# DLRM forward: by-hand row fetches moved to the last field pair, MLP rounds run ahead of the pair loop, and a re-tiled final pair with filler matmuls

A Trainium2 kernel in raw Bass, reviewed for correctness before it was run.

## The reference

~~~python
import numpy as np
import jax
import jax.numpy as jnp
def _softmax(x, axis=-1):
    return jax.nn.softmax(x, axis=axis)
def _gelu(x):
    return jax.nn.gelu(x, approximate=True)
def _silu(x):
    return jax.nn.silu(x)
def _sigmoid(x):
    return jax.nn.sigmoid(x)
def _layernorm(x, axis=-1, eps=1e-05):
    m = jnp.mean(x, axis=axis, keepdims=True)
    v = jnp.var(x, axis=axis, keepdims=True)
    return (x - m) / jnp.sqrt(v + eps)
def _scatter_add(tgt, idx, src, axis=0):
    return tgt.at[idx].add(src)
def _segment_sum(src, seg, n):
    return jax.ops.segment_sum(src, seg, n)
kernel_name = 'mk_rec_standalone_d1_rec_r8_3bae86'
def setup_inputs(seed: int=0):
    np.random.seed(seed)
    _w = jnp.asarray
    def _rec_inputs():
        import jax
        import jax.numpy as jnp
        _rk = jax.random.key(seed)
        r_dense_features = -0.00338568 + 1.0005 * jax.random.normal(jax.random.fold_in(_rk, 1), (2048, 13), jnp.float32)
        r_sparse_features = jnp.stack([jax.random.randint(jax.random.fold_in(jax.random.fold_in(_rk, 2), 0), (2048,), 2, 12500, jnp.int32), jax.random.randint(jax.random.fold_in(jax.random.fold_in(_rk, 2), 1), (2048,), 1, 99999, jnp.int32), jax.random.randint(jax.random.fold_in(jax.random.fold_in(_rk, 2), 2), (2048,), 0, 12500, jnp.int32), jax.random.randint(jax.random.fold_in(jax.random.fold_in(_rk, 2), 3), (2048,), 5, 12500, jnp.int32), jax.random.randint(jax.random.fold_in(jax.random.fold_in(_rk, 2), 4), (2048,), 20, 99993, jnp.int32), jax.random.randint(jax.random.fold_in(jax.random.fold_in(_rk, 2), 5), (2048,), 0, 99993, jnp.int32), jax.random.randint(jax.random.fold_in(jax.random.fold_in(_rk, 2), 6), (2048,), 2, 99999, jnp.int32), jax.random.randint(jax.random.fold_in(jax.random.fold_in(_rk, 2), 7), (2048,), 2, 99995, jnp.int32), jax.random.randint(jax.random.fold_in(jax.random.fold_in(_rk, 2), 8), (2048,), 0, 99999, jnp.int32), jax.random.randint(jax.random.fold_in(jax.random.fold_in(_rk, 2), 9), (2048,), 2, 99986, jnp.int32), jax.random.randint(jax.random.fold_in(jax.random.fold_in(_rk, 2), 10), (2048,), 4, 99999, jnp.int32), jax.random.randint(jax.random.fold_in(jax.random.fold_in(_rk, 2), 11), (2048,), 15, 99999, jnp.int32), jax.random.randint(jax.random.fold_in(jax.random.fold_in(_rk, 2), 12), (2048,), 0, 99989, jnp.int32), jax.random.randint(jax.random.fold_in(jax.random.fold_in(_rk, 2), 13), (2048,), 5, 99990, jnp.int32), jax.random.randint(jax.random.fold_in(jax.random.fold_in(_rk, 2), 14), (2048,), 2, 99996, jnp.int32), jax.random.randint(jax.random.fold_in(jax.random.fold_in(_rk, 2), 15), (2048,), 3, 99994, jnp.int32), jax.random.randint(jax.random.fold_in(jax.random.fold_in(_rk, 2), 16), (2048,), 0, 99998, jnp.int32), jax.random.randint(jax.random.fold_in(jax.random.fold_in(_rk, 2), 17), (2048,), 13, 99998, jnp.int32), jax.random.randint(jax.random.fold_in(jax.random.fold_in(_rk, 2), 18), (2048,), 10, 12498, jnp.int32), jax.random.randint(jax.random.fold_in(jax.random.fold_in(_rk, 2), 19), (2048,), 0, 99999, jnp.int32), jax.random.randint(jax.random.fold_in(jax.random.fold_in(_rk, 2), 20), (2048,), 0, 99995, jnp.int32), jax.random.randint(jax.random.fold_in(jax.random.fold_in(_rk, 2), 21), (2048,), 1, 99998, jnp.int32), jax.random.randint(jax.random.fold_in(jax.random.fold_in(_rk, 2), 22), (2048,), 1, 99997, jnp.int32), jax.random.randint(jax.random.fold_in(jax.random.fold_in(_rk, 2), 23), (2048,), 2, 99989, jnp.int32), jax.random.randint(jax.random.fold_in(jax.random.fold_in(_rk, 2), 24), (2048,), 6, 12500, jnp.int32), jax.random.randint(jax.random.fold_in(jax.random.fold_in(_rk, 2), 25), (2048,), 2, 99995, jnp.int32)], axis=1)
        return (r_dense_features, r_sparse_features)
    r_dense_features, r_sparse_features = _rec_inputs()
    def _L0_rec_setup():
        import jax, jax.numpy as jnp
        import numpy as np
        B = 2048
        NUM_DENSE = 13
        NUM_SPARSE = 26
        VOCAB = 12500
        EMB = 64
        MLP_DIMS = [512, 256, 64]
        TOP_OUT = 256
        TRIU_I, TRIU_J = np.triu_indices(NUM_SPARSE, k=1)
        key = jax.random.key(seed)
        ks = jax.random.split(key, 12)
        inp = {}
        inp['dense_features'] = jax.random.normal(ks[0], (B, NUM_DENSE), dtype=jnp.float32)
        inp['sparse_features'] = jax.random.randint(ks[1], (B, NUM_SPARSE), 0, VOCAB, dtype=jnp.int64)
        inp['tables'] = jax.random.normal(ks[2], (NUM_SPARSE, VOCAB, EMB), dtype=jnp.float32) * 0.01
        dims = [NUM_DENSE] + MLP_DIMS
        for li in range(3):
            fan_in = dims[li]
            inp[f'W{li}'] = jax.random.normal(ks[3 + li], (dims[li], dims[li + 1]), dtype=jnp.float32) / np.sqrt(fan_in)
            inp[f'b{li}'] = jnp.zeros((dims[li + 1],), dtype=jnp.float32)
        top_in = MLP_DIMS[-1] + NUM_SPARSE * (NUM_SPARSE - 1) // 2
        inp['Wt'] = jax.random.normal(ks[6], (top_in, TOP_OUT), dtype=jnp.float32) / np.sqrt(top_in)
        inp['bt'] = jnp.zeros((TOP_OUT,), dtype=jnp.float32)
        return inp
    _L0_rec_all = _L0_rec_setup()
    _L0_rec_in = {k: v for k, v in _L0_rec_all.items() if k in ('tables', 'W0', 'b0', 'W1', 'b1', 'W2', 'b2', 'Wt', 'bt')}
    del _L0_rec_all
    return {'r_dense_features': r_dense_features, 'r_sparse_features': r_sparse_features, 'L0_rec_tables': _L0_rec_in['tables'], 'L0_rec_W0': _L0_rec_in['W0'], 'L0_rec_b0': _L0_rec_in['b0'], 'L0_rec_W1': _L0_rec_in['W1'], 'L0_rec_b1': _L0_rec_in['b1'], 'L0_rec_W2': _L0_rec_in['W2'], 'L0_rec_b2': _L0_rec_in['b2'], 'L0_rec_Wt': _L0_rec_in['Wt'], 'L0_rec_bt': _L0_rec_in['bt']}
def reference(r_dense_features, r_sparse_features, L0_rec_tables, L0_rec_W0, L0_rec_b0, L0_rec_W1, L0_rec_b1, L0_rec_W2, L0_rec_b2, L0_rec_Wt, L0_rec_bt):
    import jax
    import jax.numpy as jnp
    def _L0_rec_ref(dense_features, sparse_features, tables, W0, b0, W1, b1, W2, b2, Wt, bt):
        import jax, jax.numpy as jnp
        import numpy as np
        B = 2048
        NUM_DENSE = 13
        NUM_SPARSE = 26
        VOCAB = 12500
        EMB = 64
        MLP_DIMS = [512, 256, 64]
        TOP_OUT = 256
        TRIU_I, TRIU_J = np.triu_indices(NUM_SPARSE, k=1)
        x = jax.nn.relu(dense_features @ W0 + b0)
        x = jax.nn.relu(x @ W1 + b1)
        dense_out = jax.nn.relu(x @ W2 + b2)
        emb = jax.vmap(lambda t, idx: t[idx], in_axes=(0, 1), out_axes=1)(tables, sparse_features)
        gram = jnp.einsum('bid,bjd->bij', emb, emb)
        interact = gram[:, TRIU_I, TRIU_J]
        features = jnp.concatenate([dense_out, interact], axis=1)
        return features @ Wt + bt
    y = _L0_rec_ref(r_dense_features, r_sparse_features, L0_rec_tables, L0_rec_W0, L0_rec_b0, L0_rec_W1, L0_rec_b1, L0_rec_W2, L0_rec_b2, L0_rec_Wt, L0_rec_bt)
    return y
_drawn_inputs = setup_inputs
def setup_inputs(seed=0):
    import zlib
    import numpy as np
    out = dict(_drawn_inputs(seed))
    spreads = {'L0_rec_b0': (0.0, 0.1),
     'L0_rec_b1': (0.0, 0.1),
     'L0_rec_b2': (0.0, 0.1),
     'L0_rec_bt': (0.0, 0.1)}
    factors = {'L0_rec_tables': 8.0}
    for name, (base, spread) in spreads.items():
        noise = np.random.default_rng([zlib.crc32(name.encode()), seed]).standard_normal(out[name].shape)
        drawn = base * np.exp(spread * noise) if base else spread * noise
        out[name] = jnp.asarray(drawn.astype(out[name].dtype))
    for name, factor in factors.items():
        out[name] = (out[name] * factor).astype(out[name].dtype)
    return out
~~~

## The kernel before

This version passed the check below.

~~~python
import concourse.bass as bass
from concourse import mybir
from contextlib import ExitStack
def bass_dlrm_forward(
    nc: bass.Bass,
    dense: bass.AP,
    sparse: bass.AP,
    tables: bass.AP,
    w0: bass.AP,
    b0: bass.AP,
    w1: bass.AP,
    b1: bass.AP,
    w2: bass.AP,
    b2: bass.AP,
    wt: bass.AP,
    bt: bass.AP,
    out: bass.AP,
):
    fp32 = mybir.dt.float32
    i32 = mybir.dt.int32
    u32 = mybir.dt.uint32
    ALU = mybir.AluOpType
    ACT = mybir.ActivationFunctionType
    P = 128
    B, ND = dense.shape
    F = sparse.shape[1]
    VOCAB, EMB = tables.shape[1], tables.shape[2]
    H0, H1, H2 = w0.shape[1], w1.shape[1], w2.shape[1]
    NO = wt.shape[1]
    US = 64
    NU = B // US
    NP = NU // 2
    PR = 3
    ROUNDS = NP // 2
    RS = 4 * US
    NK = F // 2
    FP = 32
    SQ = P // FP
    NG = US // SQ
    HG = NG // 2
    NS = F // SQ + 1
    CHUNKS = [range(0, 4), range(4, 8), range(8, 12), range(12, NK)]
    LAST = len(CHUNKS) - 1
    BY_HAND = [2, 4, 6, 8, 9, 11, 13, 15]
    HAND_K = 11
    LOADED = 32
    ROW = EMB * 4
    def gathered(m, c):
        return 2 * len([k for k in CHUNKS[c] if k != HAND_K or m not in BY_HAND])
    def all_gathered(m, c):
        return 16 * sum(gathered(i, c) for i in range(m % PR, m + 1, PR))
    def col(t, g):
        return SQ * t + g - 2
    def first_slot(g):
        return 0 if col(0, g) > 0 else 1
    sparse_v = sparse.rearrange("(h s t) f -> s h t f", h=2, t=NP)
    out_v = out.rearrange("(m t) o -> m t o", t=NP)
    dense_v = dense.rearrange("(m t) d -> m t d", t=NP)
    tables_v = tables.rearrange("f v e -> (f v) e")
    tables_bytes = tables.rearrange("f v e -> (f v e)").bitcast(mybir.dt.uint8)
    ctx = ExitStack()
    with ctx:
        def sb(name, shape, dt=fp32):
            return ctx.enter_context(nc.sbuf_tensor(name, shape, dt))
        def pb(name, shape, dt=fp32):
            return ctx.enter_context(nc.psum_tensor(name, shape, dt))
        def sem(name):
            return ctx.enter_context(nc.semaphore(name))
        ident = sb("ident", [P, P])
        raw_idx = sb("raw_idx", [P, 2, NP, F], i32)
        wrap = sb("wrap", [P, NU, NK])
        capped = sb("capped", [P, NU, NK])
        wrapped = sb("wrapped", [P, NU, NK])
        field_base = sb("field_base", [P, 1, NK], i32)
        by_hand = sb("by_hand", [P, len(BY_HAND), 2, EMB])
        hand_raw = sb("hand_raw", [NU, US, 2], i32)
        hand_wrap = sb("hand_wrap", [NU, US, 2])
        hand_capped = sb("hand_capped", [NU, US, 2])
        hand_wrapped = sb("hand_wrapped", [NU, US, 2])
        hand_row = sb("hand_row", [NU, US, 2])
        hand_off = sb("hand_off", [NU, 2 * US], u32)
        row_idx = sb("row_idx", [P, NU, NK], u32)
        emb = sb("emb", [P, PR, NK, 2, EMB])
        embT = sb("embT", [P, 2, US, FP])
        gram = sb("gram", [P, 2, NS, P])
        x_sb = sb("x_sb", [P, NP, ND])
        xT = sb("xT", [ND, NP, P])
        w0_sb = sb("w0_sb", [ND, H0])
        w1_sb = sb("w1_sb", [P, H0 // P, H1])
        w2_sb = sb("w2_sb", [P, H1 // P, H2])
        b0_sb = sb("b0_sb", [P, H0 // P])
        b1_sb = sb("b1_sb", [P, H1 // P])
        b2_sb = sb("b2_sb", [H2, 1])
        wd_sb = sb("wd_sb", [H2 + 1, NO])
        w_tri = sb("w_tri", [FP, F - 1, NO])
        w_gram = sb("w_gram", [P, NS, NO])
        h0 = sb("h0", [P, H0 // P, RS])
        h1 = sb("h1", [P, H1 // P, RS])
        h2 = sb("h2", [H2 + 1, RS])
        out_sb = sb("out_sb", [P, 2, NO])
        rowsT_ps = [pb(f"rowsT_ps_{i}", [P, 4, 2, US]) for i in range(2)]
        gram_ps = pb("gram_ps", [P, 2, HG, P])
        mlp_ps = [pb(f"mlp_ps{i}", [P, 512]) for i in range(2)]
        zeros_set = sem("zeros_set")
        ident_ready = sem("ident_ready")
        base_ready = sem("base_ready")
        idx_in = [sem("idx_in_first"), sem("idx_in_rest")]
        idx_step = sem("idx_step")
        idx_ready = sem("idx_ready")
        later_ready = sem("later_ready")
        hand_idx_in = sem("hand_idx_in")
        hand_idx_step = sem("hand_idx_step")
        hand_idx_ready = sem("hand_idx_ready")
        by_hand_in = [[sem(f"by_hand_in_{i}_{u}") for u in range(2)] for i in range(len(BY_HAND))]
        tri_zeroed = sem("tri_zeroed")
        consts_set = sem("consts_set")
        x_in = sem("x_in")
        xT_in_psum = sem("xT_in_psum")
        xT_ready = sem("xT_ready")
        mlp_w_in = sem("mlp_w_in")
        tri_in = sem("tri_in")
        w_top_in = sem("w_top_in")
        rows_in = [[sem(f"rows_in_{j}_{c}") for c in range(len(CHUNKS))] for j in range(PR)]
        rowsT_in_psum = [sem(f"rowsT_in_psum_{c}") for c in range(len(CHUNKS))]
        embT_ready = [sem(f"embT_ready_{c}") for c in range(len(CHUNKS))]
        gram_in_psum = sem("gram_in_psum")
        gram_ready = sem("gram_ready")
        gram_tail_dve = sem("gram_tail_dve")
        gram_tail_act = sem("gram_tail_act")
        l0_in_psum = sem("l0_in_psum")
        l1_in_psum = sem("l1_in_psum")
        l2_in_psum = sem("l2_in_psum")
        h0_ready = sem("h0_ready")
        h1_ready = sem("h1_ready")
        h2_ready = sem("h2_ready")
        top_in_psum = [sem(f"top_in_psum_{q}") for q in range(2)]
        out_ready = [sem(f"out_ready_{q}") for q in range(2)]
        stored = [sem(f"stored_{q}") for q in range(2)]
        FIRST = 4
        PARTS = [(0, FIRST), (FIRST, NU)]
        def tri_row(i):
            return H2 + i * (F - 1) - i * (i - 1) // 2
        def rowsT_evac(copy, c, m):
            ks = CHUNKS[c]
            return copy(embT[:, m % 2, :, 0:F].rearrange("p s (k x) -> p k x s", x=2)[:, ks.start:ks.stop],
                        rowsT_ps[c % 2][:, 0:len(ks)])
        BLOCKS = [(s, g) for s in range(SQ) for g in range(SQ)]
        DVE_BLOCKS, ACT_BLOCKS = BLOCKS[:8], BLOCKS[8:]
        LAST_PAIR = NP - 1
        def gram_evac(copy, blocks, m, half):
            by_quad = gram[:, m % 2, :, :].rearrange("p t (u a s) -> p t u a s", u=2, s=SQ)
            for s, g in blocks:
                t0 = first_slot(g)
                src = s * (F - 1) + col(t0, g) - 1
                last = copy(
                    by_quad[FP * g:FP * (g + 1), t0:NS, :, half * HG:(half + 1) * HG, s],
                    gram_ps[FP * s:FP * (s + 1), :, :, src:src + SQ * (NS - t0 - 1) + 1:SQ].rearrange(
                        "p u a t -> p t u a"))
            return last
        def fetch_rows(eng, u, m, first, stop):
            i, at = BY_HAND.index(m), u * NP + m
            for c0 in range(first, stop, LOADED):
                _, offs = nc.values_load_multi_w_load_instructions(
                    hand_off[at:at + 1, c0:c0 + LOADED], engines=[eng.engine], min_val=0,
                    max_val=(F * VOCAB - 1) * ROW,
                    skip_runtime_bounds_check_because="DVE has clamped the rows to their tables")
                for c, off in enumerate(offs, c0):
                    row = c % 2 * US + c // 2
                    eng.dma_start(by_hand[row:row + 1, i, u, :].bitcast(mybir.dt.uint8),
                                  tables_bytes[bass.ds(off, ROW)].rearrange("(a e) -> a e", a=1)
                                  ).then_inc(by_hand_in[i][u], 16)
        def wait_if_any(eng, semaphore, count):
            if not isinstance(count, int) or count > 0:
                eng.wait_ge(semaphore, count)
        block = ctx.enter_context(nc.Block())
        @block.sync
        def _(sp):
            sp.dma_start(raw_idx[0:US, :, 0:2, :], sparse_v[:, :, 0:2, :]).then_inc(idx_in[0], 16)
            for x in range(2):
                sp.dma_start(raw_idx[x * US:(x + 1) * US, :, 2:NP, :], sparse_v[:, :, 2:NP, :]).then_inc(
                    idx_in[1], 16)
            for h in range(2):
                sp.dma_start(hand_raw[h * NP:(h + 1) * NP, :, :], sparse_v[:, h, :, 2 * HAND_K:2 * HAND_K + 2].rearrange(
                    "s t x -> t s x")).then_inc(hand_idx_in, 16)
            sp.dma_start(w1_sb[:, :, :], w1.rearrange("(c p) n -> p c n", p=P)).then_inc(mlp_w_in, 16)
            sp.dma_start(w2_sb[:, :, :], w2.rearrange("(c p) n -> p c n", p=P)).then_inc(mlp_w_in, 16)
            sp.dma_start(wd_sb[0:H2, :], wt[0:H2, :]).then_inc(w_top_in, 16)
            sp.dma_start(wd_sb[H2:H2 + 1, :], bt.rearrange("(a n) -> a n", a=1)).then_inc(w_top_in, 16)
            sp.wait_ge(hand_idx_ready, 1)
            fetch_rows(sp, 0, BY_HAND[0], 0, P)
            sp.wait_ge(tri_zeroed, 1)
            for i in range(F - 1):
                n = F - 1 - i
                sp.dma_start(w_tri[i:i + 1, i:F - 1, :],
                             wt[tri_row(i):tri_row(i) + n, :].rearrange("(a j) n -> a j n", a=1)).then_inc(tri_in, 16)
            sp.wait_ge(tri_in, 16 * (F - 1))
            for g in range(SQ):
                t0 = first_slot(g)
                sp.dma_start(w_gram[FP * g:FP * (g + 1), t0:NS, :],
                             w_tri[:, col(t0, g) - 1:F - 1:SQ, :]).then_inc(w_top_in, 16)
            for m in BY_HAND[1:]:
                fetch_rows(sp, 0, m, 0, P)
            for q in range(2):
                sp.wait_ge(stored[q], 16 * ROUNDS)
        @block.gpsimd
        def _(pool):
            for x in range(2):
                nc.gpsimd.iota(field_base[x * US:(x + 1) * US, 0, :], pattern=[[2 * VOCAB, NK]],
                               base=x * VOCAB, channel_multiplier=0).then_inc(base_ready, 1)
            pool.wait_ge(base_ready, 2)
            pool.wait_ge(zeros_set, 1)
            nc.gpsimd.affine_select(out=ident[:, :], in_=ident[:, :], pattern=[[-1, P]], base=0,
                                    channel_multiplier=1, compare_op=ALU.not_equal, fill=1.0).then_inc(ident_ready, 1)
            def gather(m):
                wait_if_any(pool, rowsT_in_psum[LAST], m + 1 - PR)
                if m == FIRST // 2:
                    pool.wait_ge(later_ready, 1)
                nc.gpsimd.nop(nofuse=True)
                for c, ks in enumerate(CHUNKS):
                    for k in ks:
                        if k == HAND_K and m in BY_HAND:
                            continue
                        for u in range(2):
                            nc.gpsimd.indirect_dma_start(
                                emb[:, m % PR, k, u, :], None, tables_v[:, :],
                                bass.IndirectOffsetOnAxis(ap=row_idx[:, 2 * m + u, k:k + 1], axis=0),
                            ).then_inc(rows_in[m % PR][c], 16)
            pool.wait_ge(idx_ready, 1)
            for m in range(NP):
                gather(m)
        @block.vector
        def _(dve):
            nc.vector.memset(ident[:, :], 0.0).then_inc(zeros_set, 1)
            nc.vector.memset(w_gram[:, 0, :], 0.0)
            steps = [0]
            for part, (u0, u1) in enumerate(PARTS):
                dve.wait_ge(idx_in[part], 32)
                halves = [(slice(x * US, (x + 1) * US),
                           raw_idx[x * US:(x + 1) * US, :, u0 // 2:u1 // 2, x:F:2].rearrange("s h t k -> s t h k"))
                          for x in range(2)]
                def by_unit(buf, rows):
                    return buf[rows, u0:u1, :].rearrange("s (t h) k -> s t h k", h=2)
                for rows, raw in halves:
                    nc.vector.tensor_scalar(by_unit(wrap, rows), raw, 0.0, float(VOCAB), ALU.is_lt, ALU.mult)
                    last = nc.vector.tensor_scalar(by_unit(capped, rows), raw, float(VOCAB - 1), None, ALU.min)
                last.then_inc(idx_step, 1)
                dve.wait_ge(idx_step, 2 * part + 1)
                nc.vector.tensor_tensor(wrapped[:, u0:u1, :], capped[:, u0:u1, :], wrap[:, u0:u1, :],
                                        ALU.add).then_inc(idx_step, 1)
                dve.wait_ge(idx_step, 2 * part + 2)
                if part == 0:
                    dve.wait_ge(base_ready, 2)
                dst = row_idx[:, u0:u1, :]
                nc.vector.scalar_tensor_tensor(
                    out=dst, in0=wrapped[:, u0:u1, :], scalar=0.0,
                    in1=field_base[:, :, :].to_broadcast([P, u1 - u0, NK]), op0=ALU.max,
                    op1=ALU.add).then_inc(idx_ready if part == 0 else later_ready, 1)
            dve.wait_ge(hand_idx_in, 32)
            nc.vector.tensor_scalar(hand_wrap[:, :, :], hand_raw[:, :, :], 0.0, float(VOCAB), ALU.is_lt, ALU.mult)
            nc.vector.tensor_scalar(hand_capped[:, :, :], hand_raw[:, :, :], float(VOCAB - 1), None,
                                    ALU.min).then_inc(hand_idx_step, 1)
            dve.wait_ge(hand_idx_step, 1)
            nc.vector.tensor_tensor(hand_wrapped[:, :, :], hand_capped[:, :, :], hand_wrap[:, :, :],
                                    ALU.add).then_inc(hand_idx_step, 1)
            dve.wait_ge(hand_idx_step, 2)
            for x in range(2):
                last = nc.vector.tensor_scalar(hand_row[:, :, x], hand_wrapped[:, :, x], 0.0,
                                               float((2 * HAND_K + x) * VOCAB), ALU.max, ALU.add)
            last.then_inc(hand_idx_step, 1)
            dve.wait_ge(hand_idx_step, 3)
            nc.vector.tensor_scalar(hand_off[:, :], hand_row[:, :, :].rearrange("n s x -> n (s x)"), float(ROW),
                                    None, ALU.mult).then_inc(hand_idx_ready, 1)
            nc.vector.memset(embT[:, :, :, F:FP], 0.0)
            nc.vector.memset(gram[:, :, 0, :], 0.0)
            nc.vector.memset(h2[H2:H2 + 1, :], 1.0).then_inc(consts_set, 1)
            nc.vector.memset(w_tri[:, :, :], 0.0).then_inc(tri_zeroed, 1)
            dve.wait_ge(consts_set, 1)
            def embT_evac(m):
                wait_if_any(dve, gram_in_psum, (m - 1) * 2)
                for c in range(len(CHUNKS)):
                    dve.wait_ge(rowsT_in_psum[c], m + 1)
                    rowsT_evac(nc.vector.tensor_copy, c, m).then_inc(embT_ready[c], 1)
            def gram_blocks(m, half):
                wait_if_any(dve, top_in_psum[m % 2], m // 2)
                dve.wait_ge(gram_in_psum, 2 * m + half + 1)
                if m < LAST_PAIR:
                    gram_evac(nc.vector.tensor_copy, BLOCKS, m, half).then_inc(gram_ready, 1)
                else:
                    gram_evac(nc.vector.tensor_copy, DVE_BLOCKS, m, half).then_inc(gram_tail_dve, 1)
            def relu(out, in_, bias):
                return nc.vector.tensor_scalar(out, in_, bias, 0.0, ALU.add, ALU.max)
            def l0_evac(r):
                for half in range(2):
                    dve.wait_ge(l0_in_psum, r * 2 + half + 1)
                    for m in range(2):
                        c = 2 * half + m
                        last = relu(h0[:, c, :], mlp_ps[half][:, m * RS:(m + 1) * RS], b0_sb[:, c:c + 1])
                last.then_inc(h0_ready, 1)
            def l1_evac(r):
                dve.wait_ge(l1_in_psum, r + 1)
                for m in range(2):
                    last = relu(h1[:, m, :], mlp_ps[0][:, m * RS:(m + 1) * RS], b1_sb[:, m:m + 1])
                last.then_inc(h1_ready, 1)
            def l2_evac(r):
                dve.wait_ge(l2_in_psum, r + 1)
                relu(h2[0:H2, :], mlp_ps[1][0:H2, 0:RS], b2_sb[:, 0:1]).then_inc(h2_ready, 1)
            def out_evac(m):
                q = m % 2
                dve.wait_ge(top_in_psum[q], m // 2 + 1)
                wait_if_any(dve, stored[q], m // 2 * 16)
                nc.vector.tensor_copy(out_sb[:, q, :], mlp_ps[q][:, 0:NO]).then_inc(out_ready[q], 1)
            def vector_round(r):
                embT_evac(2 * r)
                gram_blocks(2 * r, 0)
                if r > 0:
                    out_evac(2 * r - 1)
                gram_blocks(2 * r, 1)
                l0_evac(r)
                if r < ROUNDS - 1:
                    embT_evac(2 * r + 1)
                    gram_blocks(2 * r + 1, 0)
                    l1_evac(r)
                    gram_blocks(2 * r + 1, 1)
                    l2_evac(r)
                    out_evac(2 * r)
                else:
                    l1_evac(r)
                    l2_evac(r)
                    out_evac(2 * r)
                    embT_evac(2 * r + 1)
                    gram_blocks(2 * r + 1, 0)
                    gram_blocks(2 * r + 1, 1)
            dve.wait_ge(mlp_w_in, 96)
            for r in range(ROUNDS):
                vector_round(r)
            out_evac(LAST_PAIR)
        @block.scalar
        def _(act):
            act.dma_start(raw_idx[US:P, :, 0:2, :], sparse_v[:, :, 0:2, :]).then_inc(idx_in[0], 16)
            act.dma_start(x_sb[:, :, :], dense_v).then_inc(x_in, 16)
            act.dma_start(w0_sb[:, :], w0).then_inc(mlp_w_in, 16)
            with nc.allow_non_contiguous_dma(reason="bias columns"):
                act.dma_start(b0_sb[:, :], b0.rearrange("(c p) -> p c", p=P)).then_inc(mlp_w_in, 16)
                act.dma_start(b1_sb[:, :], b1.rearrange("(c p) -> p c", p=P)).then_inc(mlp_w_in, 16)
                act.dma_start(b2_sb[:, :], b2.rearrange("(p c) -> p c", c=1)).then_inc(mlp_w_in, 16)
            for i in range(4):
                act.wait_ge(xT_in_psum, i + 1)
                nc.scalar.copy(xT[:, 4 * i:4 * i + 4, :], rowsT_ps[i % 2][0:ND, :, :, :]).then_inc(xT_ready, 1)
            def store(m):
                act.wait_ge(out_ready[m % 2], m // 2 + 1)
                act.dma_start(out_v[:, m:m + 1, :], out_sb[:, m % 2:m % 2 + 1, :]).then_inc(stored[m % 2], 16)
            pieces = [(m, c0) for m in BY_HAND for c0 in range(0, P, LOADED)]
            act.wait_ge(hand_idx_ready, 1)
            for i, (m, c0) in enumerate(pieces):
                for done in range(LAST_PAIR):
                    if done * 7 // 3 + 6 == i:
                        store(done)
                fetch_rows(act, 1, m, c0, c0 + LOADED)
            for done in range(LAST_PAIR):
                if done * 7 // 3 + 6 >= len(pieces):
                    store(done)
            act.wait_ge(top_in_psum[LAST_PAIR % 2], LAST_PAIR // 2)
            for half in range(2):
                act.wait_ge(gram_in_psum, LAST_PAIR * 2 + half + 1)
                gram_evac(nc.scalar.copy, ACT_BLOCKS, LAST_PAIR, half).then_inc(gram_tail_act, 1)
            store(LAST_PAIR)
        @block.tensor
        def _(pe):
            pe.wait_ge(ident_ready, 1)
            pe.wait_ge(x_in, 16)
            for t in range(NP):
                i, u = t // 4, t % 4
                if u == 0 and i >= 2:
                    pe.wait_ge(xT_ready, i - 1)
                last = nc.tensor.transpose(rowsT_ps[i % 2][0:ND, u, :, :], x_sb[:, t, :], ident[:, :])
                if u == 3:
                    last.then_inc(xT_in_psum, 1)
            pe.wait_ge(xT_ready, 4)
            pe.wait_ge(mlp_w_in, 96)
            pe.wait_ge(consts_set, 1)
            def mlp_l0(r):
                for half in range(2):
                    wait_if_any(pe, out_ready[half], r)
                    nc.tensor.nop(nofuse=True)
                    for m in range(2):
                        c = 2 * half + m
                        last = nc.tensor.matmul(mlp_ps[half][:, m * RS:(m + 1) * RS], w0_sb[:, c * P:(c + 1) * P],
                                                xT[:, bass.ds(r * 2, 2), :], start=True, stop=True)
                    last.then_inc(l0_in_psum, 1)
            def mlp_l1(r):
                pe.wait_ge(h0_ready, r + 1)
                for m in range(2):
                    for c in range(H0 // P):
                        last = nc.tensor.matmul(mlp_ps[0][:, m * RS:(m + 1) * RS], w1_sb[:, c, m * P:(m + 1) * P],
                                                h0[:, c, :], start=(c == 0), stop=(c == H0 // P - 1))
                last.then_inc(l1_in_psum, 1)
            def mlp_l2(r):
                pe.wait_ge(h1_ready, r + 1)
                for c in range(H1 // P):
                    last = nc.tensor.matmul(mlp_ps[1][0:H2, 0:RS], w2_sb[:, c, :], h1[:, c, :],
                                            start=(c == 0), stop=(c == H1 // P - 1))
                last.then_inc(l2_in_psum, 1)
            def transposes(m):
                for c, ks in enumerate(CHUNKS):
                    pe.wait_ge(rows_in[m % PR][c], all_gathered(m, c))
                    own = HAND_K in ks and m in BY_HAND
                    if own:
                        for u in range(2):
                            pe.wait_ge(by_hand_in[BY_HAND.index(m)][u], 16 * P)
                    wait_if_any(pe, embT_ready[(c + 2) % 4], m if c < 2 else m + 1)
                    nc.tensor.nop(nofuse=True)
                    for k in ks:
                        rows = by_hand[:, BY_HAND.index(m), :, :] if own and k == HAND_K else emb[:, m % PR, k, :, :]
                        last = nc.tensor.transpose(rowsT_ps[c % 2][:, k - ks.start, :, :],
                                                   rows.rearrange("p u e -> p (u e)"), ident[:, :])
                    last.then_inc(rowsT_in_psum[c], 1)
            def gram_products(m, half):
                if m == LAST_PAIR and half == 1:
                    pe.wait_ge(gram_tail_dve, 1)
                    pe.wait_ge(gram_tail_act, 1)
                else:
                    wait_if_any(pe, gram_ready, 2 * m + half)
                pe.wait_ge(embT_ready[LAST], m + 1)
                nc.tensor.nop(nofuse=True)
                for a in range(HG):
                    for u in range(2):
                        at = (half * HG + a) * SQ
                        samples = embT[u * EMB:(u + 1) * EMB, m % 2, at:at + SQ, :]
                        last = nc.tensor.matmul(gram_ps[:, u, a, 0:SQ * (F - 1)], samples.rearrange("p s f -> p (s f)"),
                                                samples[:, :, 1:F], start=True, stop=True)
                last.then_inc(gram_in_psum, 1)
            def top(m):
                q = m % 2
                pe.wait_ge(h2_ready, m // 2 + 1)
                nc.tensor.matmul(mlp_ps[q][:, 0:NO], h2[:, q * P:(q + 1) * P], wd_sb[:, :], start=True, stop=False)
                if m == LAST_PAIR:
                    pe.wait_ge(gram_tail_dve, 2)
                    pe.wait_ge(gram_tail_act, 2)
                else:
                    pe.wait_ge(gram_ready, 2 * m + 2)
                for t in range(NS):
                    last = nc.tensor.matmul(mlp_ps[q][:, 0:NO], gram[:, q, t, :], w_gram[:, t, :],
                                            start=False, stop=(t == NS - 1))
                last.then_inc(top_in_psum[q], 1)
            def tensor_round(r):
                transposes(2 * r)
                gram_products(2 * r, 0)
                if r > 0:
                    top(2 * r - 1)
                gram_products(2 * r, 1)
                mlp_l0(r)
                if r < ROUNDS - 1:
                    transposes(2 * r + 1)
                    gram_products(2 * r + 1, 0)
                    mlp_l1(r)
                    gram_products(2 * r + 1, 1)
                    mlp_l2(r)
                    if r == 0:
                        pe.wait_ge(w_top_in, 96)
                        pe.wait_ge(tri_zeroed, 1)
                    top(2 * r)
                else:
                    mlp_l1(r)
                    mlp_l2(r)
                    top(2 * r)
                    transposes(2 * r + 1)
                    gram_products(2 * r + 1, 0)
                    gram_products(2 * r + 1, 1)
            for r in range(ROUNDS):
                tensor_round(r)
            top(LAST_PAIR)
_INS = ['r_dense_features', 'r_sparse_features', 'L0_rec_tables', 'L0_rec_W0', 'L0_rec_b0', 'L0_rec_W1',
        'L0_rec_b1', 'L0_rec_W2', 'L0_rec_b2', 'L0_rec_Wt', 'L0_rec_bt']
_OUTS = [((2048, 256), 'float32')]
def kernel(**inputs):
    import numpy as _np
    import concourse.bacc as _bacc
    from concourse import mybir as _mybir
    from concourse.bass_utils import run_bass_kernel_spmd as _run
    nc = _bacc.Bacc("TRN2", target_bir_lowering=False, num_devices=1)
    arrays, args = {}, []
    for name in _INS:
        a = _np.ascontiguousarray(inputs[name])
        arrays[f"in_{name}_dram"] = a
        args.append(nc.dram_tensor(f"in_{name}_dram", a.shape, _mybir.dt.from_np(a.dtype), kind="ExternalInput").ap())
    for i, (shape, dtype) in enumerate(_OUTS):
        dt = _mybir.dt.from_np(_np.dtype(dtype))
        args.append(nc.dram_tensor(f"out_{i}_dram", shape, dt, kind="ExternalOutput").ap())
    bass_dlrm_forward(nc, *args)
    r = _run(nc, [arrays], core_ids=[0])
    got = tuple(r.results[0][f"out_{i}_dram"] for i in range(len(_OUTS)))
    return got[0]
~~~

## The change

The change shortens the tail of the kernel. The last pair of units is gathered by halves of its samples, four fields to a transpose, so that the first half's gram products can start before the second half's rows arrive. The MLP rounds run one per pair ahead of the top layer, with `h2` keeping one slot per round, so they are off the critical path at the end. One more pair takes its `HAND_K` rows from the SP and ACT queues, and a few throwaway matmuls keep TensorE busy while the last rows land.

~~~diff
--- before.py
+++ after.py
@@ -40,12 +40,18 @@
     HG = NG // 2
     NS = F // SQ + 1
     CHUNKS = [range(0, 4), range(4, 8), range(8, 12), range(12, NK)]
     LAST = len(CHUNKS) - 1
-    BY_HAND = [2, 4, 6, 8, 9, 11, 13, 15]
-    HAND_K = 11
+    BY_HAND = [2, 4, 5, 7, 9, 10, 12, 14, 15]
+    HAND_K = NK - 1
     LOADED = 32
     ROW = EMB * 4
+    LAST_PAIR = NP - 1
+    LK = 2 * HAND_K // SQ
+    HS = US // 2
+    LAST_CHUNKS = [(0, 0, 4), (0, 4, LK), None, (1, 0, 4), (1, 4, 5), (1, 5, LK)]
+    HALF_DONE = [3, 6]
+    SPARE = [4, 3, 5]
     def gathered(m, c):
         return 2 * len([k for k in CHUNKS[c] if k != HAND_K or m not in BY_HAND])
     def all_gathered(m, c):
         return 16 * sum(gathered(i, c) for i in range(m % PR, m + 1, PR))
@@ -79,8 +85,14 @@
         hand_wrapped = sb("hand_wrapped", [NU, US, 2])
         hand_row = sb("hand_row", [NU, US, 2])
         hand_off = sb("hand_off", [NU, 2 * US], u32)
         row_idx = sb("row_idx", [P, NU, NK], u32)
+        last_raw = sb("last_raw", [P, 4, F], i32)
+        last_wrap = sb("last_wrap", [P, 4, LK])
+        last_capped = sb("last_capped", [P, 4, LK])
+        last_wrapped = sb("last_wrapped", [P, 4, LK])
+        last_row = sb("last_row", [P, 4, LK])
+        last_idx = sb("last_idx", [P, 4, LK], u32)
         emb = sb("emb", [P, PR, NK, 2, EMB])
         embT = sb("embT", [P, 2, US, FP])
         gram = sb("gram", [P, 2, NS, P])
         x_sb = sb("x_sb", [P, NP, ND])
@@ -95,9 +107,9 @@
         w_tri = sb("w_tri", [FP, F - 1, NO])
         w_gram = sb("w_gram", [P, NS, NO])
         h0 = sb("h0", [P, H0 // P, RS])
         h1 = sb("h1", [P, H1 // P, RS])
-        h2 = sb("h2", [H2 + 1, RS])
+        h2 = sb("h2", [H2 + 1, ROUNDS, RS])
         out_sb = sb("out_sb", [P, 2, NO])
         rowsT_ps = [pb(f"rowsT_ps_{i}", [P, 4, 2, US]) for i in range(2)]
         gram_ps = pb("gram_ps", [P, 2, HG, P])
         mlp_ps = [pb(f"mlp_ps{i}", [P, 512]) for i in range(2)]
@@ -107,8 +119,13 @@
         idx_in = [sem("idx_in_first"), sem("idx_in_rest")]
         idx_step = sem("idx_step")
         idx_ready = sem("idx_ready")
         later_ready = sem("later_ready")
+        last_idx_in = sem("last_idx_in")
+        last_idx_ready = sem("last_idx_ready")
+        last_rows_in = [sem(f"last_rows_in_{i}") for i in range(len(LAST_CHUNKS))]
+        last_rowsT_in_psum = sem("last_rowsT_in_psum")
+        last_embT_ready = sem("last_embT_ready")
         hand_idx_in = sem("hand_idx_in")
         hand_idx_step = sem("hand_idx_step")
         hand_idx_ready = sem("hand_idx_ready")
         by_hand_in = [[sem(f"by_hand_in_{i}_{u}") for u in range(2)] for i in range(len(BY_HAND))]
@@ -145,9 +162,16 @@
             return copy(embT[:, m % 2, :, 0:F].rearrange("p s (k x) -> p k x s", x=2)[:, ks.start:ks.stop],
                         rowsT_ps[c % 2][:, 0:len(ks)])
         BLOCKS = [(s, g) for s in range(SQ) for g in range(SQ)]
         DVE_BLOCKS, ACT_BLOCKS = BLOCKS[:8], BLOCKS[8:]
-        LAST_PAIR = NP - 1
+        def last_rowsT_evac(copy, i):
+            if LAST_CHUNKS[i] is None:
+                return copy(embT[:, LAST_PAIR % 2, :, 2 * HAND_K:F].rearrange("p s x -> p x s"),
+                            rowsT_ps[i % 2][:, 0, :, :])
+            half, k0, k1 = LAST_CHUNKS[i]
+            return copy(embT[:, LAST_PAIR % 2, half * HS:(half + 1) * HS, SQ * k0:SQ * k1].rearrange(
+                            "p s (k x) -> p k x s", x=SQ),
+                        rowsT_ps[i % 2][:, 0:k1 - k0].rearrange("p k y (x s) -> p k (y x) s", s=HS))
         def gram_evac(copy, blocks, m, half):
             by_quad = gram[:, m % 2, :, :].rearrange("p t (u a s) -> p t u a s", u=2, s=SQ)
             for s, g in blocks:
                 t0 = first_slot(g)
@@ -225,10 +249,23 @@
                                 emb[:, m % PR, k, u, :], None, tables_v[:, :],
                                 bass.IndirectOffsetOnAxis(ap=row_idx[:, 2 * m + u, k:k + 1], axis=0),
                             ).then_inc(rows_in[m % PR][c], 16)
             pool.wait_ge(idx_ready, 1)
-            for m in range(NP):
+            for m in range(LAST_PAIR):
                 gather(m)
+            pool.wait_ge(rowsT_in_psum[LAST], LAST_PAIR + 1 - PR)
+            pool.wait_ge(last_idx_ready, 1)
+            nc.gpsimd.nop(nofuse=True)
+            for i, chunk in enumerate(LAST_CHUNKS):
+                if chunk is None:
+                    continue
+                half, k0, k1 = chunk
+                for k in range(k0, k1):
+                    for u in range(2):
+                        nc.gpsimd.indirect_dma_start(
+                            emb[:, LAST_PAIR % PR, half * LK + k, u, :], None, tables_v[:, :],
+                            bass.IndirectOffsetOnAxis(ap=last_idx[:, half * 2 + u, k:k + 1], axis=0),
+                        ).then_inc(last_rows_in[i], 16)
         @block.vector
         def _(dve):
             nc.vector.memset(ident[:, :], 0.0).then_inc(zeros_set, 1)
             nc.vector.memset(w_gram[:, 0, :], 0.0)
@@ -271,9 +308,9 @@
             nc.vector.tensor_scalar(hand_off[:, :], hand_row[:, :, :].rearrange("n s x -> n (s x)"), float(ROW),
                                     None, ALU.mult).then_inc(hand_idx_ready, 1)
             nc.vector.memset(embT[:, :, :, F:FP], 0.0)
             nc.vector.memset(gram[:, :, 0, :], 0.0)
-            nc.vector.memset(h2[H2:H2 + 1, :], 1.0).then_inc(consts_set, 1)
+            nc.vector.memset(h2[H2:H2 + 1, :, :], 1.0).then_inc(consts_set, 1)
             nc.vector.memset(w_tri[:, :, :], 0.0).then_inc(tri_zeroed, 1)
             dve.wait_ge(consts_set, 1)
             def embT_evac(m):
                 wait_if_any(dve, gram_in_psum, (m - 1) * 2)
@@ -302,38 +339,61 @@
                     last = relu(h1[:, m, :], mlp_ps[0][:, m * RS:(m + 1) * RS], b1_sb[:, m:m + 1])
                 last.then_inc(h1_ready, 1)
             def l2_evac(r):
                 dve.wait_ge(l2_in_psum, r + 1)
-                relu(h2[0:H2, :], mlp_ps[1][0:H2, 0:RS], b2_sb[:, 0:1]).then_inc(h2_ready, 1)
+                relu(h2[0:H2, r, :], mlp_ps[1][0:H2, 0:RS], b2_sb[:, 0:1]).then_inc(h2_ready, 1)
             def out_evac(m):
                 q = m % 2
                 dve.wait_ge(top_in_psum[q], m // 2 + 1)
                 wait_if_any(dve, stored[q], m // 2 * 16)
                 nc.vector.tensor_copy(out_sb[:, q, :], mlp_ps[q][:, 0:NO]).then_inc(out_ready[q], 1)
-            def vector_round(r):
-                embT_evac(2 * r)
-                gram_blocks(2 * r, 0)
-                if r > 0:
-                    out_evac(2 * r - 1)
-                gram_blocks(2 * r, 1)
+            def mlp_evac(r):
                 l0_evac(r)
-                if r < ROUNDS - 1:
-                    embT_evac(2 * r + 1)
-                    gram_blocks(2 * r + 1, 0)
-                    l1_evac(r)
-                    gram_blocks(2 * r + 1, 1)
-                    l2_evac(r)
-                    out_evac(2 * r)
-                else:
-                    l1_evac(r)
-                    l2_evac(r)
-                    out_evac(2 * r)
-                    embT_evac(2 * r + 1)
-                    gram_blocks(2 * r + 1, 0)
-                    gram_blocks(2 * r + 1, 1)
+                l1_evac(r)
+                l2_evac(r)
+            def last_index():
+                dve.wait_ge(last_idx_in, 128)
+                for x in range(SQ):
+                    rows, raw = slice(x * HS, (x + 1) * HS), last_raw[x * HS:(x + 1) * HS, :, x:SQ * LK:SQ]
+                    nc.vector.tensor_scalar(last_wrap[rows], raw, 0.0, float(VOCAB), ALU.is_lt, ALU.mult)
+                    last = nc.vector.tensor_scalar(last_capped[rows], raw, float(VOCAB - 1), None, ALU.min)
+                last.then_inc(hand_idx_step, 1)
+                dve.wait_ge(hand_idx_step, 4)
+                nc.vector.tensor_tensor(last_wrapped[:, :, :], last_capped[:, :, :], last_wrap[:, :, :],
+                                        ALU.add).then_inc(hand_idx_step, 1)
+                dve.wait_ge(hand_idx_step, 5)
+                nc.vector.scalar_tensor_tensor(
+                    out=last_row[:, :, :], in0=last_wrapped[:, :, :], scalar=0.0,
+                    in1=field_base[:, :, 0:2 * LK:2].to_broadcast([P, 4, LK]), op0=ALU.max,
+                    op1=ALU.add).then_inc(hand_idx_step, 1)
+                dve.wait_ge(hand_idx_step, 6)
+                for x in range(SQ):
+                    rows = slice(x * HS, (x + 1) * HS)
+                    last = nc.vector.tensor_scalar(last_idx[rows], last_row[rows], float((x - x // 2) * VOCAB), None,
+                                                   ALU.add)
+                last.then_inc(last_idx_ready, 1)
             dve.wait_ge(mlp_w_in, 96)
-            for r in range(ROUNDS):
-                vector_round(r)
+            mlp_evac(0)
+            for m in range(LAST_PAIR):
+                embT_evac(m)
+                gram_blocks(m, 0)
+                if m > 0:
+                    out_evac(m - 1)
+                gram_blocks(m, 1)
+                if m + 1 < ROUNDS:
+                    mlp_evac(m + 1)
+                if m == 1:
+                    last_index()
+            dve.wait_ge(gram_in_psum, (LAST_PAIR - 1) * 2)
+            for i in range(HALF_DONE[0]):
+                dve.wait_ge(last_rowsT_in_psum, i + 1)
+                last_rowsT_evac(nc.vector.tensor_copy, i).then_inc(last_embT_ready, 1)
+            out_evac(LAST_PAIR - 1)
+            gram_blocks(LAST_PAIR, 0)
+            for i in range(HALF_DONE[0], HALF_DONE[1]):
+                dve.wait_ge(last_rowsT_in_psum, i + 1)
+                last_rowsT_evac(nc.vector.tensor_copy, i).then_inc(last_embT_ready, 1)
+            gram_blocks(LAST_PAIR, 1)
             out_evac(LAST_PAIR)
         @block.scalar
         def _(act):
             act.dma_start(raw_idx[US:P, :, 0:2, :], sparse_v[:, :, 0:2, :]).then_inc(idx_in[0], 16)
@@ -342,8 +402,12 @@
             with nc.allow_non_contiguous_dma(reason="bias columns"):
                 act.dma_start(b0_sb[:, :], b0.rearrange("(c p) -> p c", p=P)).then_inc(mlp_w_in, 16)
                 act.dma_start(b1_sb[:, :], b1.rearrange("(c p) -> p c", p=P)).then_inc(mlp_w_in, 16)
                 act.dma_start(b2_sb[:, :], b2.rearrange("(p c) -> p c", c=1)).then_inc(mlp_w_in, 16)
+            for x in range(SQ):
+                for a in range(2):
+                    act.dma_start(last_raw[x * HS:(x + 1) * HS, 2 * a:2 * a + 2, :],
+                                  sparse_v[a * HS:(a + 1) * HS, :, LAST_PAIR, :]).then_inc(last_idx_in, 16)
             for i in range(4):
                 act.wait_ge(xT_in_psum, i + 1)
                 nc.scalar.copy(xT[:, 4 * i:4 * i + 4, :], rowsT_ps[i % 2][0:ND, :, :, :]).then_inc(xT_ready, 1)
             def store(m):
@@ -352,13 +416,13 @@
             pieces = [(m, c0) for m in BY_HAND for c0 in range(0, P, LOADED)]
             act.wait_ge(hand_idx_ready, 1)
             for i, (m, c0) in enumerate(pieces):
                 for done in range(LAST_PAIR):
-                    if done * 7 // 3 + 6 == i:
+                    if done * 7 // 3 + 7 == i:
                         store(done)
                 fetch_rows(act, 1, m, c0, c0 + LOADED)
             for done in range(LAST_PAIR):
-                if done * 7 // 3 + 6 >= len(pieces):
+                if done * 7 // 3 + 7 >= len(pieces):
                     store(done)
             act.wait_ge(top_in_psum[LAST_PAIR % 2], LAST_PAIR // 2)
             for half in range(2):
                 act.wait_ge(gram_in_psum, LAST_PAIR * 2 + half + 1)
@@ -378,10 +442,11 @@
             pe.wait_ge(xT_ready, 4)
             pe.wait_ge(mlp_w_in, 96)
             pe.wait_ge(consts_set, 1)
             def mlp_l0(r):
+                wait_if_any(pe, h2_ready, r)
                 for half in range(2):
-                    wait_if_any(pe, out_ready[half], r)
+                    wait_if_any(pe, out_ready[half], (r - half) // 2)
                     nc.tensor.nop(nofuse=True)
                     for m in range(2):
                         c = 2 * half + m
                         last = nc.tensor.matmul(mlp_ps[half][:, m * RS:(m + 1) * RS], w0_sb[:, c * P:(c + 1) * P],
@@ -399,8 +464,30 @@
                 for c in range(H1 // P):
                     last = nc.tensor.matmul(mlp_ps[1][0:H2, 0:RS], w2_sb[:, c, :], h1[:, c, :],
                                             start=(c == 0), stop=(c == H1 // P - 1))
                 last.then_inc(l2_in_psum, 1)
+            def last_transposes(i):
+                if LAST_CHUNKS[i] is None:
+                    for u in range(2):
+                        pe.wait_ge(by_hand_in[BY_HAND.index(LAST_PAIR)][u], 16 * P)
+                    rows = [by_hand[:, BY_HAND.index(LAST_PAIR), :, :]]
+                else:
+                    half, k0, k1 = LAST_CHUNKS[i]
+                    pe.wait_ge(last_rows_in[i], 16 * 2 * (k1 - k0))
+                    rows = [emb[:, LAST_PAIR % PR, half * LK + k, :, :] for k in range(k0, k1)]
+                if i < 2:
+                    pe.wait_ge(embT_ready[i + 2], LAST_PAIR)
+                else:
+                    pe.wait_ge(last_embT_ready, i - 1)
+                nc.tensor.nop(nofuse=True)
+                for n, row in enumerate(rows):
+                    last = nc.tensor.transpose(rowsT_ps[i % 2][:, n, :, :], row.rearrange("p u e -> p (u e)"),
+                                               ident[:, :])
+                last.then_inc(last_rowsT_in_psum, 1)
+            def spare(n):
+                pe.wait_ge(out_ready[(LAST_PAIR - 1) % 2], (LAST_PAIR - 1) // 2 + 1)
+                for _ in range(n):
+                    nc.tensor.matmul(mlp_ps[(LAST_PAIR - 1) % 2][:, 0:NO], ident[:, :], w_gram[:, 0, :], start=True, stop=True)
             def transposes(m):
                 for c, ks in enumerate(CHUNKS):
                     pe.wait_ge(rows_in[m % PR][c], all_gathered(m, c))
                     own = HAND_K in ks and m in BY_HAND
@@ -419,9 +506,12 @@
                     pe.wait_ge(gram_tail_dve, 1)
                     pe.wait_ge(gram_tail_act, 1)
                 else:
                     wait_if_any(pe, gram_ready, 2 * m + half)
-                pe.wait_ge(embT_ready[LAST], m + 1)
+                if m == LAST_PAIR:
+                    pe.wait_ge(last_embT_ready, HALF_DONE[half])
+                else:
+                    pe.wait_ge(embT_ready[LAST], m + 1)
                 nc.tensor.nop(nofuse=True)
                 for a in range(HG):
                     for u in range(2):
                         at = (half * HG + a) * SQ
@@ -430,10 +520,10 @@
                                                 samples[:, :, 1:F], start=True, stop=True)
                 last.then_inc(gram_in_psum, 1)
             def top(m):
                 q = m % 2
-                pe.wait_ge(h2_ready, m // 2 + 1)
-                nc.tensor.matmul(mlp_ps[q][:, 0:NO], h2[:, q * P:(q + 1) * P], wd_sb[:, :], start=True, stop=False)
+                pe.wait_ge(h2_ready, min(m + 2, ROUNDS))
+                nc.tensor.matmul(mlp_ps[q][:, 0:NO], h2[:, m // 2, q * P:(q + 1) * P], wd_sb[:, :], start=True, stop=False)
                 if m == LAST_PAIR:
                     pe.wait_ge(gram_tail_dve, 2)
                     pe.wait_ge(gram_tail_act, 2)
                 else:
@@ -441,34 +531,36 @@
                 for t in range(NS):
                     last = nc.tensor.matmul(mlp_ps[q][:, 0:NO], gram[:, q, t, :], w_gram[:, t, :],
                                             start=False, stop=(t == NS - 1))
                 last.then_inc(top_in_psum[q], 1)
-            def tensor_round(r):
-                transposes(2 * r)
-                gram_products(2 * r, 0)
-                if r > 0:
-                    top(2 * r - 1)
-                gram_products(2 * r, 1)
+            def mlp(r):
                 mlp_l0(r)
-                if r < ROUNDS - 1:
-                    transposes(2 * r + 1)
-                    gram_products(2 * r + 1, 0)
-                    mlp_l1(r)
-                    gram_products(2 * r + 1, 1)
-                    mlp_l2(r)
-                    if r == 0:
-                        pe.wait_ge(w_top_in, 96)
-                        pe.wait_ge(tri_zeroed, 1)
-                    top(2 * r)
-                else:
-                    mlp_l1(r)
-                    mlp_l2(r)
-                    top(2 * r)
-                    transposes(2 * r + 1)
-                    gram_products(2 * r + 1, 0)
-                    gram_products(2 * r + 1, 1)
-            for r in range(ROUNDS):
-                tensor_round(r)
+                mlp_l1(r)
+                mlp_l2(r)
+            mlp(0)
+            for m in range(LAST_PAIR):
+                transposes(m)
+                gram_products(m, 0)
+                if m == 1:
+                    pe.wait_ge(w_top_in, 96)
+                    pe.wait_ge(tri_zeroed, 1)
+                if m > 0:
+                    top(m - 1)
+                gram_products(m, 1)
+                if m + 1 < ROUNDS:
+                    mlp(m + 1)
+            last_transposes(0)
+            last_transposes(1)
+            top(LAST_PAIR - 1)
+            last_transposes(2)
+            gram_products(LAST_PAIR, 0)
+            last_transposes(3)
+            spare(SPARE[0])
+            last_transposes(4)
+            spare(SPARE[1])
+            last_transposes(5)
+            gram_products(LAST_PAIR, 1)
+            spare(SPARE[2])
             top(LAST_PAIR)
 _INS = ['r_dense_features', 'r_sparse_features', 'L0_rec_tables', 'L0_rec_W0', 'L0_rec_b0', 'L0_rec_W1',
         'L0_rec_b1', 'L0_rec_W2', 'L0_rec_b2', 'L0_rec_Wt', 'L0_rec_bt']
 _OUTS = [((2048, 256), 'float32')]
~~~

## The check

The check is the build for the chip, then a run in the instruction-level simulator with its race detector on. The run must end, and the outputs must be finite and agree with the reference within bounds. The ways it can end:

A. it passes
B. a data race: two accesses to the same memory (SBUF, PSUM or DRAM) that nothing orders, a PSUM bank conflict among them
C. a semaphore race: a wait that different increments can meet, or an increment or clear that is not ordered with a wait and can change what the wait sees
D. deadlock or hang: instructions wait on each other for ever, whether the build finds the cycle, the simulator stops, or the run times out
E. NaN or inf turns up in an output or on the way
F. wrong values: finite, but they differ from the reference by more than the check allows
G. a read of memory that was never written or still holds another tile's data, or an access out of bounds
H. the build refuses the kernel: no space, an operand or instruction that the hardware rules do not allow, or a check of the builder such as low-precision accumulation
I. the chip stops the program with an error

## The review, before the run

The constants come out as NP=16, LAST_PAIR=15, LK=6, HS=32, ROUNDS=8, HAND_K=12.

**`mlp_ps` reuse (riskiest).** Both banks are shared by the MLP and `top`, and bank 0 also by `spare`.
- `mlp_l0(r)` runs after `top(r-2)`. It waits `out_ready[half]` for `(r - half) // 2`: r//2 even evacuations for bank 0 and (r-1)//2 odd ones for bank 1, which are exactly the tops already issued. For r=0, half=1 the count is -1 and `wait_if_any` skips it.
- `wait_if_any(pe, h2_ready, r)` covers the previous round's `l1_evac` and `l2_evac` reads.
- `top(m)` waits `min(m + 2, ROUNDS)`, so round m+1, already issued, has been evacuated.
- From m=7 on no MLP wait protects `out_evac(m-2)`. However, `gram_products(m+1, 0)` precedes `top(m)` and waits `gram_ready` 2m+2. VectorE raises that in `gram_blocks(m, 1)`, after `out_evac(m-1)`.
- `top(14)` has the `embT_ready[3]` ≥ 15 wait of `last_transposes(1)`, and that evacuation follows `out_evac(12)`.
- `spare` writes bank 0 after `out_ready[0]` ≥ 8, which is `out_evac(14)`. Nothing reads bank 0 afterwards. `top(15)` uses bank 1, and `out_evac(13)` precedes `gram_ready` 30.

**Final pair: transposes and `embT`.**
- `rowsT_ps`: chunks 0 and 1 wait for pair 14's chunks 2 and 3 (`embT_ready[i + 2]` ≥ 15). Later chunks wait `last_embT_ready` ≥ i-1, the evacuation of chunk i-2 from the same bank.
- `embT` parity 1: VectorE waits `gram_in_psum` ≥ 28, so pair 13 is finished.
- Half 0 needs chunks 0 to 2 (`HALF_DONE` 3). Chunks 3 to 5 write only samples 32 to 63.

**Layout.**
- `last_raw[x*32+s, 2a+h]` takes fields 4k+x through `x:SQ * LK:SQ`, six each.
- `field_base[:, :, 0:2 * LK:2]` gives 4k·VOCAB + (x//2)·VOCAB, and `(x - x // 2) * VOCAB` completes (4k+x)·VOCAB. Values stay below 325000, exact in fp32.
- After the transpose, `"p k y (x s) -> p k (y x) s"` has strides 64 and 32, which merge. The destination is field 4k+x.
- The by-hand chunk writes fields 24 and 25 for all 64 samples.

**Counts.**
- `last_idx_in` gets eight DMAs, 128.
- Each `last_rows_in[i]` gets 32·(k1-k0), which is what PE waits for.
- `hand_idx_step` continues 4, 5, 6 and guards every read-after-write in `last_index`.
- `emb` slot 0 was pair 12's, and Pool waits `rowsT_in_psum[LAST]` ≥ 13.
- Chunk 3 now gathers nothing for by-hand pairs. `all_gathered` is 0 at m=2 and m=5, so `pe.wait_ge(rows_in[m % PR][c], ...)` waits for 0. That is trivially met, and the by-hand waits guard the data. Pair 8's first increments come after `rowsT_in_psum[LAST]` ≥ 6.

**Deadlock on ACT.**
- There are 36 pieces, with `store(done)` at 7, 9, 11, 14, 16, 18, 21, 23, 25, 28, 30, 32, 35, and the last two after the loop.
- `out_evac(done)` needs pairs up to done+1. Done=4 at piece 16 needs pair 5, complete at piece 11. Done=11 at piece 32 needs pair 12, complete at 27.
- `store(14)` needs pair 15's rows, all issued by then.
- PE's tail order and VectorE's agree: `out_evac(14)` precedes `gram_blocks(15, 0)`, so `spare` and `last_transposes(5)` can proceed.

**Other.**
- `h2` has its own slot per round, and its ones row is set for all rounds before `consts_set`.
- `h0` and `h1` are rewritten only after PE passes the next layer's matmuls.
- In the tail, VectorE and ScalarE read `gram_ps` in different quadrants. The Trainium skill's PSUM page makes bank × quadrant the unit of collision.
- `w_gram[:, 0, :]`, read by `spare`, is fully written and waited for.
- SBUF use is near 130 KiB per partition, PSUM stays at 8 banks, and semaphores are under 100.

Least trusted: the implicit protection of `mlp_ps` in `top` for m ≥ 7. It holds through VectorE program order and `gram_ready`.

A 88%, B 4%, C 2%, D 2%, E 0.5%, F 1.5%, G 0.5%, H 1%, I 0.5%

Forecast: A

## The result

The version passed the check.

## An earlier try

An earlier version of this change failed with a data race:

~~~text
RaceCondition: Serialization hazard (Pool instruction with Q7 core 0 writing SBUF partitions 32-47 then Pool instruction with Q7 core 2 writing SBUF partitions 32-47): the earlier instruction is Pool instruction #7 and engine Pool is only synchronized with Pool instructions through #4 when the current instruction issues; two Q7 cores both reading, or both writing, the same 16 SBUF partitions at the same time can corrupt data and hang the Pool engine (seen on trn2 hardware). Make the Pool engine wait for the earlier instruction's completion before it issues the current one.
Earlier instruction:
I-3590 :  PL Iota out=[dt.int32@last_base_set+384:[[12, 32], [1, 12]]] pattern=[[25000, 12]] base=12500 channel_multiplier=0  update:S[base_ready]++1
Current instruction:
I-3593 :  PL Iota out=[dt.int32@field_base_set:[[13, 64], [1, 13]]] pattern=[[25000, 13]] base=0 channel_multiplier=0  update:S[base_ready]++1
~~~

From that version to this one:

~~~diff
--- before.py
+++ after.py
@@ -90,7 +90,7 @@
         last_wrap = sb("last_wrap", [P, 4, LK])
         last_capped = sb("last_capped", [P, 4, LK])
         last_wrapped = sb("last_wrapped", [P, 4, LK])
-        last_base = sb("last_base", [P, 1, 2 * LK], i32)
+        last_row = sb("last_row", [P, 4, LK])
         last_idx = sb("last_idx", [P, 4, LK], u32)
         emb = sb("emb", [P, PR, NK, 2, EMB])
         embT = sb("embT", [P, 2, US, FP])
@@ -228,13 +228,10 @@
                 sp.wait_ge(stored[q], 16 * ROUNDS)
         @block.gpsimd
         def _(pool):
-            for x in range(SQ):
-                nc.gpsimd.iota(last_base[x * HS:(x + 1) * HS, 0, :], pattern=[[2 * VOCAB, 2 * LK]],
-                               base=x * VOCAB, channel_multiplier=0).then_inc(base_ready, 1)
             for x in range(2):
                 nc.gpsimd.iota(field_base[x * US:(x + 1) * US, 0, :], pattern=[[2 * VOCAB, NK]],
                                base=x * VOCAB, channel_multiplier=0).then_inc(base_ready, 1)
-            pool.wait_ge(base_ready, 6)
+            pool.wait_ge(base_ready, 2)
             pool.wait_ge(zeros_set, 1)
             nc.gpsimd.affine_select(out=ident[:, :], in_=ident[:, :], pattern=[[-1, P]], base=0,
                                     channel_multiplier=1, compare_op=ALU.not_equal, fill=1.0).then_inc(ident_ready, 1)
@@ -289,7 +286,7 @@
                                         ALU.add).then_inc(idx_step, 1)
                 dve.wait_ge(idx_step, 2 * part + 2)
                 if part == 0:
-                    dve.wait_ge(base_ready, 6)
+                    dve.wait_ge(base_ready, 2)
                 dst = row_idx[:, u0:u1, :]
                 nc.vector.scalar_tensor_tensor(
                     out=dst, in0=wrapped[:, u0:u1, :], scalar=0.0,
@@ -365,8 +362,15 @@
                                         ALU.add).then_inc(hand_idx_step, 1)
                 dve.wait_ge(hand_idx_step, 5)
                 nc.vector.scalar_tensor_tensor(
-                    out=last_idx[:, :, :], in0=last_wrapped[:, :, :], scalar=0.0,
-                    in1=last_base[:, :, 0::2].to_broadcast([P, 4, LK]), op0=ALU.max, op1=ALU.add).then_inc(last_idx_ready, 1)
+                    out=last_row[:, :, :], in0=last_wrapped[:, :, :], scalar=0.0,
+                    in1=field_base[:, :, 0:2 * LK:2].to_broadcast([P, 4, LK]), op0=ALU.max,
+                    op1=ALU.add).then_inc(hand_idx_step, 1)
+                dve.wait_ge(hand_idx_step, 6)
+                for x in range(SQ):
+                    rows = slice(x * HS, (x + 1) * HS)
+                    last = nc.vector.tensor_scalar(last_idx[rows], last_row[rows], float((x - x // 2) * VOCAB), None,
+                                                   ALU.add)
+                last.then_inc(last_idx_ready, 1)
             dve.wait_ge(mlp_w_in, 96)
             mlp_evac(0)
             for m in range(LAST_PAIR):
@@ -480,8 +484,9 @@
                                                ident[:, :])
                 last.then_inc(last_rowsT_in_psum, 1)
             def spare(n):
+                pe.wait_ge(out_ready[(LAST_PAIR - 1) % 2], (LAST_PAIR - 1) // 2 + 1)
                 for _ in range(n):
-                    nc.tensor.matmul(mlp_ps[0][:, NO:2 * NO], ident[:, :], w_gram[:, 0, :], start=True, stop=True)
+                    nc.tensor.matmul(mlp_ps[(LAST_PAIR - 1) % 2][:, 0:NO], ident[:, :], w_gram[:, 0, :], start=True, stop=True)
             def transposes(m):
                 for c, ks in enumerate(CHUNKS):
                     pe.wait_ge(rows_in[m % PR][c], all_gathered(m, c))
~~~

## Which parts matter

Each of these was run through the same check:

- the change without its part at lines 312 to 356 (from `def vector_round(r):`) of the kernel before: deadlocked ("DeadlockException: Deadlock detected! / simulate(): machine quiescent with 52 timeline(s) still parked — deadlock: /   core 0 I-3586: parked on SemWait { wait: SyncWait { sync_type: semaphore, id: 181, ant_name: Some("stored_0"), wait_mode: sem_ge_imm, wait_value: Some(128), wait_reg: None }, receive_overhead_ns: 0 }")
- the change without its part at lines 423 to 470 (from `pe.wait_ge(embT_ready[LAST], m + 1)`) of the kernel before: was refused by the build ("IndexError: slice (Some(0), Some(128), None) for dimension 1 is out of range [0, 8] for [65, 8, 256] /   line 431, in bass_dlrm_forward: @block.tensor /   line 557, in _: tensor_round(r)")

## Why

**Pool writes (the earlier try decides).** The earlier version filled `last_base` with four 32-partition iotas, then `field_base` with two 64-partition iotas, with no wait between them. The message pairs the iota at `last_base_set+384` (12 × 32, so partition 32; base 12500, so x=1) with the first `field_base` iota.

By the message, core 0 writes partitions 32-47 in the first instruction and core 2 writes them in the second. They write different tensors, so address overlap is not the test.

The passing version has no `last_base`. Its two remaining iotas cover partitions 0-63 and 64-127, and `pool.wait_ge(base_ready, 2)` stands before the 128-partition `affine_select`. Dropping that wait should bring back the same kind of hazard; not run.

The bases now come from `field_base[:, :, 0:2 * LK:2]`, which holds 4k·VOCAB plus VOCAB on partitions 64-127. `float((x - x // 2) * VOCAB)` adds 0, 1, 1 and 2 vocabularies for x = 0 to 3, giving (4k+x)·VOCAB.

**Engine order (the run without lines 312 to 356).**
- TensorE now issues `mlp(0)` before `transposes(0)`. Inside `mlp(0)`, `pe.wait_ge(h0_ready, r + 1)` comes before anything that raises `rowsT_in_psum`.
- The old `vector_round(0)` runs `embT_evac(0)`, which waits for `rowsT_in_psum[0]`, before `l0_evac(0)`, which raises `h0_ready`.
- So TensorE waits for VectorE's later instruction and VectorE waits for TensorE's later one.

The message names only the final `stored_0` wait for 128, so this cycle is read from code. That part also held `last_index`, without which Pool's `last_idx_ready` wait could never end. In the passing version `mlp_evac(0)` comes first and the VectorE loop mirrors TensorE's.

**`h2` slots.** The run without lines 423 to 470 was refused: slice 0 to 128 of a dimension of 8 in `[65, 8, 256]`. The new shape and `h2[:, m // 2, q * P:(q + 1) * P]` must change together. That run says nothing about ordering.

**`mlp_ps` reuse.**
- Before `mlp_l0(r)`, TensorE has issued `top(0)` to `top(r-2)`: r//2 even ones and (r-1)//2 odd ones. `(r - half) // 2` counts exactly those. `wait_if_any(pe, h2_ready, r)` covers the previous round's evacuations.
- The old count `r` would ask for evacuations of tops not yet issued. At r=1 it needs `out_evac(0)` before `top(0)`, which stands later in TensorE's code. This slip would deadlock; not run.
- `top(m)` waits `min(m + 2, ROUNDS)`, so the MLP round issued ahead of it has been evacuated.
- From m=8 no MLP wait stands between `top(m-2)` and `top(m)`; at m=7 `mlp_l0(7)` has still waited for `out_ready[1]` ≥ 3, which is `out_evac(5)`. `gram_products(m+1, 0)` waits for `gram_ready` 2m+2, raised by `gram_blocks(m, 1)` after `out_evac(m-1)`. For m=14 that product comes after `top(14)`, and the `embT_ready[3]` ≥ 15 wait covers it, since `embT_evac(14)` follows `out_evac(12)`.

**`spare`.** It now waits for `out_ready[0]` ≥ 8, which is `out_evac(14)`, the last read of bank 0. The earlier form had no wait and wrote columns `NO:2 * NO` of that bank. By code, the latest VectorE steps TensorE has waited for by then are `gram_ready` 30 and `last_embT_ready` ≥ 3, both in `gram_products(15, 0)` and both raised before `out_evac(14)`, so nothing ordered the first filler matmuls with that read. The Trainium skill's PSUM page counts disjoint columns of one bank and quadrant as a collision. The earlier try stopped at the Pool race, so this was not run.

**Last pair.** Chunks 0 and 1 wait for pair 14's evacuations of the same banks, and later chunks for chunk i-2. VectorE waits for `gram_in_psum` ≥ 28 before rewriting `embT`. Chunks 3 to 5 write samples 32 to 63 while the first gram half reads 0 to 31.

**Not settled.** No run isolates the `spare` wait, the store offset of 7, or the benefit of `SPARE` and of the split last pair.

## On a chip

The pass leaves open whether the filler matmuls and the split last pair save time, since TensorE's clock follows its recent activity (the Trainium skill's page "TensorE: Matmul & The Clock Gate") and no chip run is shown. Reuse of the `mlp_ps` banks in late pairs rests on one VectorE instruction finishing before a later one raises its semaphore; that is read from the code and was not tried on a chip.

## The review in hindsight

The forecast was right. The step it trusted least holds by the code, though no run isolates it: "`gram_products(m+1, 0)` precedes `top(m)` and waits `gram_ready` 2m+2", joined to `out_evac(m-1)` standing before `gram_blocks(m, 1)`. Counting `(r - half) // 2` against the tops already issued closed the other half of `mlp_ps`.

Two gaps remain, neither of which hides a fault in this version. The deadlock section works through ACT and the tail ("PE's tail order and VectorE's agree") but never sets the main loops side by side. Yet the run with the VectorE part left out deadlocked, and the head of the two loops explains it: `mlp(0)` before `transposes(0)` on one engine needs `mlp_evac(0)` before `embT_evac(0)` on the other.

The review also takes `field_base` only as arithmetic. It does not say what orders the Pool writes, the two iotas and the `affine_select`, which is where the earlier try failed. The lines that close it are the disjoint slices `field_base[x * US:(x + 1) * US, 0, :]` and `pool.wait_ge(base_ready, 2)`.

The `spare` analysis named the needed wait and the evacuation behind it correctly.

## What to carry to other kernels

When work on one in-order engine is moved ahead, write its order beside that of the engine that consumes it; a wait placed before the instruction that feeds the other engine deadlocks when the other engine must be fed before it can meet that wait. When a buffer gains a dimension, change every index into it in the same edit. When the count of uses issued before a point changes, recompute each wait there from the new order.
